# A change to a kernel

A Trainium2 kernel in raw Bass. Each change is traced through the code before it is run; then its result is given, and at the end why.

## The inputs

The reference program's inputs, by name, type and shape:

~~~text
x: float32 [32, 32, 512]
condB_coeff: float32 [32]
itok_B_0_15: int32 [32]
mask_Bx4096x4096_ik1: int32 [32, 512, 512]
L0_cond_W: float32 [512, 512]
L0_cond_b: float32 [512]
L1_cond_weights: float32 [16, 32, 32]
~~~

## The kernel

This version passes the check below.

~~~python
from contextlib import ExitStack
import concourse.bass as bass
from concourse import mybir
F32 = mybir.dt.float32
I32 = mybir.dt.int32
ALU = mybir.AluOpType
ACT = mybir.ActivationFunctionType
AX_X = mybir.AxisListType.X
P = 128
def cond_resid_kernel(
    nc: bass.Bass,
    x: bass.AP,
    coeff: bass.AP,
    cond: bass.AP,
    mask: bass.AP,
    W: bass.AP,
    bias: bass.AP,
    weights: bass.AP,
    out: bass.AP,
):
    B, S, D = x.shape
    NCOND, C, _ = weights.shape
    T = D // P
    BG = P // S
    G = B // BG
    SLOTS = 2 * BG
    EARLY = 3
    LAST = G - 1
    HALF = D // 2
    PIECES = [(2, 0, 2 * D), (2, 2 * D, 4 * D),
              (3, 0, 2 * D), (3, 2 * D, 3 * D), (3, 3 * D, 3 * D + HALF), (3, 3 * D + HALF, 4 * D)]
    assert S == C == 32 and T == BG == 4 and G % 2 == 0 and B * S == 2 * T * P and 2 * NCOND == C
    x_v = x.rearrange("b s d -> (b s) d").rearrange("(n p r) d -> n p (r d)", n=2, r=T)
    out_v = out.rearrange("(g b) s d -> g (b s) d", b=BG)
    mask_v = mask.rearrange("b (p t) o -> b p (t o)", p=P)
    w_v = W.rearrange("(p q) i -> p q i", q=T)
    cw_v = weights.rearrange("n c d -> n (c d)")
    with ExitStack() as ctx:
        def sb(name, shape, dt=F32):
            return ctx.enter_context(nc.sbuf_tensor(name, shape, dt))
        def pb(name, shape):
            return ctx.enter_context(nc.psum_tensor(name, shape, F32))
        def sem(name):
            return ctx.enter_context(nc.semaphore(name))
        raw = sb("raw", [P, SLOTS, T * D], I32)
        sgn = sb("sgn", [P, SLOTS, T * D])
        x_in = sgn[:, SLOTS - 2:SLOTS, :]
        xT = sb("xT", [P, T, B * S])
        x1 = sb("x1", [P, SLOTS, D])
        w_in = x1[:, 0:T, :]
        cw = x1[0:NCOND, T:T + C * C // D, :].rearrange("n a e -> n (a e)")
        y = sb("y", [P, G, D])
        wT = sb("wT", [P, T * D])
        w2 = sb("w2", [P, B, C])
        w2r = sb("w2r", [P, G, BG * C + 1])
        ident = sb("ident", [P, P])
        ident_c = sb("ident_c", [P, C])
        kq = sb("kq", [P, 1])
        ones = sb("ones", [C, P])
        row = sb("row", [1, 2 * B])
        cond_row = sb("cond_row", [1, B], I32)
        wrap = sb("wrap", [1, 2 * B])
        bias_row = sb("bias_row", [1, D])
        bias_all = sb("bias_all", [P, D])
        twice_c = sb("twice_c", [P, B])
        minus_c = sb("minus_c", [P, B])
        onehot = sb("onehot", [NCOND, T, B])
        acc = [pb(f"acc{n}", [P, D]) for n in range(BG)]
        mix = [pb(f"mix{n}", [P, D]) for n in range(2)]
        gat = [pb(f"gat{n}", [P, D]) for n in range(2)]
        xtr = [[mix[1], acc[0], acc[1], acc[2]], [mix[1], gat[0], gat[1], mix[0]]]
        mask_landed = [sem(f"mask_landed{n}") for n in range(SLOTS)]
        piece_landed = [sem(f"piece_landed{n}") for n in range(len(PIECES))]
        w_landed = sem("w_landed")
        x_landed = [sem(f"x_landed{n}") for n in range(2)]
        small_landed = sem("small_landed")
        cw_landed = sem("cw_landed")
        ident_zero = sem("ident_zero")
        ident_ready = sem("ident_ready")
        kq_ready = sem("kq_ready")
        ones_ready = sem("ones_ready")
        table_step = sem("table_step")
        row_ready = sem("row_ready")
        bc_done = sem("bc_done")
        bias_done = sem("bias_done")
        bias_ready = sem("bias_ready")
        coeff_ready = sem("coeff_ready")
        onehot_ready = sem("onehot_ready")
        gather_done = sem("gather_done")
        w2_turned = sem("w2_turned")
        w2_ready = sem("w2_ready")
        colsum_done = sem("colsum_done")
        colsum_ready = sem("colsum_ready")
        wT_done = sem("wT_done")
        wT_act = sem("wT_act")
        wT_dve = sem("wT_dve")
        xtr_done = sem("xtr_done")
        xT_act = sem("xT_act")
        xT_dve = sem("xT_dve")
        signs = sem("signs")
        signs_act = sem("signs_act")
        acc_done = sem("acc_done")
        x1_ready = sem("x1_ready")
        mix_done = sem("mix_done")
        y_ready = sem("y_ready")
        stored = sem("stored")
        last_stored = sem("last_stored")
        block = ctx.enter_context(nc.Block())
        @block.sync
        def _(sp):
            def load_mask(b):
                if b >= SLOTS:
                    sp.wait_ge(signs, b - SLOTS + 1)
                sp.dma_start(raw[:, b % SLOTS, :], mask_v[b, :, :]).then_inc(mask_landed[b % SLOTS], 16)
            def store(g):
                sp.wait_ge(y_ready, g + 1)
                sp.dma_start(out_v[g, :, :], y[:, g, :]).then_inc(stored, 16)
            sp.dma_start(w_in, w_v).then_inc(w_landed, 16)
            sp.dma_start(x_in[:, 0, :], x_v[0, :, :]).then_inc(x_landed[0], 16)
            for b in range(B - 2):
                load_mask(b)
                if b == 2:
                    sp.dma_start(x_in[:, 1, :], x_v[1, :, :]).then_inc(x_landed[1], 16)
                g = (b - 2 * SLOTS - BG + 1) // BG
                if b % BG == BG - 1 and 0 <= g < EARLY:
                    store(g)
            for n, (j, lo, hi) in enumerate(PIECES):
                sp.wait_ge(signs, B - SLOTS - BG + j + 1)
                sp.dma_start(raw[:, BG + j, lo:hi], mask_v[BG * LAST + j, :, lo:hi]).then_inc(piece_landed[n], 16)
            for g in range(EARLY, LAST):
                store(g)
            sp.wait_ge(y_ready, LAST + 1)
            sp.dma_start(out_v[LAST, 0:P - S, :], y[0:P - S, LAST, :]).then_inc(last_stored, 16)
            sp.wait_ge(y_ready, LAST + 2)
            sp.dma_start(out_v[LAST, P - S:P, 0:HALF], y[P - S:P, LAST, 0:HALF]).then_inc(last_stored, 16)
            sp.wait_ge(last_stored, 48)
            sp.wait_ge(stored, 16 * LAST)
        @block.gpsimd
        def _(pool):
            nc.gpsimd.memset(ident[:, :], 0.0).then_inc(ident_zero, 1)
            pool.wait_ge(ident_zero, 1)
            nc.gpsimd.affine_select(out=ident[:, :], in_=ident[:, :], compare_op=ALU.not_equal, fill=1.0,
                                    base=0, pattern=[[-1, P]], channel_multiplier=1).then_inc(ident_ready, 1)
            nc.gpsimd.iota(kq[:, :], [[0, 1]], base=0, channel_multiplier=1,
                           allow_small_or_imprecise_dtypes=True).then_inc(kq_ready, 1)
            pool.wait_ge(table_step, 1)
            pool.wait_ge(w2_turned, 2)
            nc.gpsimd.tensor_tensor(
                w2r[:, :, 0:BG * C].rearrange("p g (b d) -> p g b d", b=BG),
                w2[:, :, :].rearrange("p (g b) d -> p g b d", b=BG),
                ident_c[:, :].unsqueeze(1).unsqueeze(1).to_broadcast([P, G, BG, C]),
                ALU.add).then_inc(w2_ready, 1)
        @block.scalar
        def _(act):
            act.dma_start(cond_row[:, :], cond.unsqueeze(0)).then_inc(small_landed, 16)
            act.dma_start(row[:, B:2 * B], coeff.unsqueeze(0)).then_inc(small_landed, 16)
            act.dma_start(bias_row[:, :], bias.unsqueeze(0)).then_inc(small_landed, 16)
            act.dma_start(cw, cw_v).then_inc(cw_landed, 16)
            for t in range(0, T, 2):
                act.wait_ge(wT_done, t + 1)
                nc.scalar.activation(wT[:, D * t:D * t + D], acc[t][:, :], ACT.Copy).then_inc(wT_act, 1)
            def copy_x(n, t):
                act.wait_ge(xtr_done, T * n + t + 1)
                nc.scalar.activation(xT[:, t, D * n:D * n + D], xtr[n][t][:, :], ACT.Copy).then_inc(xT_act, 1)
            copy_x(0, 0)
            copy_x(0, 2)
            act.wait_ge(bias_done, 1)
            nc.scalar.activation(bias_all[:, :], mix[0][:, :], ACT.Copy).then_inc(bias_ready, 1)
            def evacuate(b):
                g, j = b // BG, b % BG
                act.wait_ge(acc_done, b + 1)
                if j == 0 and g >= 2:
                    act.wait_ge(mix_done, g - 1)
                nc.scalar.activation(x1[:, b % SLOTS, :], acc[j][:, :], ACT.Copy).then_inc(x1_ready, 1)
            def convert_piece(n, lo, hi):
                j = PIECES[n][0]
                b = BG * LAST + j
                act.wait_ge(piece_landed[n], 16)
                act.wait_ge(acc_done, b - SLOTS + 1)
                nc.scalar.activation(sgn[:, BG + j, lo:hi], raw[:, BG + j, lo:hi], ACT.Identity,
                                     bias=minus_c[:, b:b + 1], scale=twice_c[:, b:b + 1]).then_inc(signs_act, 1)
            for b in range(3):
                evacuate(b)
            copy_x(1, 0)
            copy_x(1, 2)
            for b in range(3, B - 3):
                evacuate(b)
            convert_piece(0, 0, 2 * D)
            evacuate(B - 3)
            convert_piece(2, 0, D)
            convert_piece(4, 3 * D, 3 * D + HALF)
            evacuate(B - 2)
            act.wait_ge(acc_done, B)
            nc.scalar.activation(x1[:, SLOTS - 1, 0:HALF], acc[3][:, 0:HALF], ACT.Copy).then_inc(x1_ready, 1)
            act.wait_ge(acc_done, B + 1)
            nc.scalar.activation(x1[:, SLOTS - 1, HALF:D], gat[0][:, 0:HALF], ACT.Copy).then_inc(x1_ready, 1)
            act.wait_ge(y_ready, LAST + 3)
            act.dma_start(out_v[LAST, P - S:P, HALF:D], y[P - S:P, LAST, HALF:D]).then_inc(last_stored, 16)
        @block.vector
        def _(dve):
            nc.vector.memset(ones[:, :], 1.0).then_inc(ones_ready, 1)
            dve.wait_ge(ident_ready, 1)
            nc.vector.tensor_reduce(ident_c[:, :], ident[:, :].rearrange("p (k c) -> p c k", c=C),
                                    AX_X, ALU.add).then_inc(table_step, 1)
            dve.wait_ge(small_landed, 48)
            nc.vector.tensor_scalar(wrap[:, 0:B], cond_row[:, :], 0.0, float(NCOND), ALU.is_lt, ALU.mult)\
                .then_inc(table_step, 1)
            dve.wait_ge(table_step, 2)
            nc.vector.tensor_tensor(wrap[:, B:2 * B], cond_row[:, :], wrap[:, 0:B], ALU.add)\
                .then_inc(table_step, 1)
            dve.wait_ge(table_step, 3)
            nc.vector.tensor_scalar(row[:, 0:B], wrap[:, B:2 * B], 0.0, float(NCOND - 1), ALU.max, ALU.min)\
                .then_inc(row_ready, 1)
            def copy_w(t):
                dve.wait_ge(wT_done, t + 1)
                nc.vector.tensor_copy(wT[:, D * t:D * t + D], acc[t][:, :]).then_inc(wT_dve, 1)
            copy_w(1)
            dve.wait_ge(bc_done, 1)
            dve.wait_ge(kq_ready, 1)
            nc.vector.tensor_scalar(onehot[:, :, :], mix[0][0:NCOND, 0:B].unsqueeze(1).to_broadcast([NCOND, T, B]),
                                    kq[0:NCOND, 0:1], None, ALU.is_equal).then_inc(onehot_ready, 1)
            nc.vector.tensor_scalar(twice_c[:, :], mix[0][:, B:2 * B], 2.0, None, ALU.mult).then_inc(coeff_ready, 1)
            nc.vector.tensor_scalar(minus_c[:, :], mix[0][:, B:2 * B], -1.0, None, ALU.mult).then_inc(coeff_ready, 1)
            copy_w(3)
            def copy_x(n, t):
                dve.wait_ge(xtr_done, T * n + t + 1)
                nc.vector.tensor_copy(xT[:, t, D * n:D * n + D], xtr[n][t][:, :]).then_inc(xT_dve, 1)
            copy_x(0, 1)
            copy_x(0, 3)
            def convert(b):
                dve.wait_ge(mask_landed[b % SLOTS], 16 * (b // SLOTS) + 16)
                if b >= SLOTS:
                    dve.wait_ge(acc_done, b - SLOTS + 1)
                elif b >= SLOTS - 2:
                    dve.wait_ge(xtr_done, T * (b - SLOTS + 3))
                nc.vector.tensor_scalar(sgn[:, b % SLOTS, :], raw[:, b % SLOTS, :], twice_c[:, b:b + 1],
                                        minus_c[:, b:b + 1], ALU.mult, ALU.add).then_inc(signs, 1)
            def convert_piece(n, lo, hi):
                j = PIECES[n][0]
                b = BG * LAST + j
                dve.wait_ge(piece_landed[n], 16)
                dve.wait_ge(acc_done, b - SLOTS + 1)
                nc.vector.tensor_scalar(sgn[:, BG + j, lo:hi], raw[:, BG + j, lo:hi], twice_c[:, b:b + 1],
                                        minus_c[:, b:b + 1], ALU.mult, ALU.add).then_inc(signs, 1)
            def turn_weights(n):
                dve.wait_ge(gather_done, 1)
                nc.vector.transpose(
                    w2[:, :, n * NCOND:n * NCOND + NCOND].rearrange("p b d -> p d b"),
                    gat[n][:, :].rearrange("p (d c) -> p d c", c=C)).then_inc(w2_turned, 1)
            def finish(g, bank, p0, p1, lo, hi):
                nc.vector.scalar_tensor_tensor(y[p0:p1, g, lo:hi], bias_all[p0:p1, lo:hi],
                                               w2r[p0:p1, g, BG * C:BG * C + 1], bank,
                                               ALU.mult, ALU.add).then_inc(y_ready, 1)
            dve.wait_ge(coeff_ready, 2)
            for b in range(3):
                convert(b)
            turn_weights(0)
            turn_weights(1)
            convert(3)
            copy_x(1, 1)
            copy_x(1, 3)
            for b in range(4, 2 * BG):
                convert(b)
            dve.wait_ge(colsum_done, 1)
            nc.vector.tensor_copy(w2r[:, :, BG * C:BG * C + 1], gat[0][:, 0:G].unsqueeze(2)).then_inc(colsum_ready, 1)
            dve.wait_ge(colsum_ready, 1)
            dve.wait_ge(bias_ready, 1)
            for g in range(LAST):
                dve.wait_ge(mix_done, g + 1)
                finish(g, mix[g % 2][:, :], 0, P, 0, D)
                if g < LAST - 2:
                    for j in range(BG):
                        convert(BG * g + 2 * BG + j)
                elif g == LAST - 2:
                    convert(B - 4)
                    convert(B - 3)
                    convert_piece(1, 2 * D, 4 * D)
                    convert_piece(2, D, 2 * D)
                    convert_piece(3, 2 * D, 3 * D)
                    convert_piece(5, 3 * D + HALF, 4 * D)
            dve.wait_ge(mix_done, G)
            finish(LAST, mix[1][0:P - S, :], 0, P - S, 0, D)
            dve.wait_ge(mix_done, G + 1)
            finish(LAST, acc[0][P - S:P, 0:HALF], P - S, P, 0, HALF)
            dve.wait_ge(mix_done, G + 2)
            finish(LAST, acc[1][P - S:P, 0:HALF], P - S, P, HALF, D)
        @block.tensor
        def _(pe):
            def transpose_w(t):
                for q in range(T):
                    to = acc[t][:, :].rearrange("p (a q) -> p q a", q=T)[:, q, :]
                    block_w = w_in[:, q, :].rearrange("p (a t) -> p t a", t=T)[:, t, :]
                    if q == t:
                        nc.tensor.matmul(to, block_w, ident[:, :], start=True, stop=False)
                        last = nc.tensor.matmul(to, ident[:, :], ident[:, :], start=False, stop=True)
                    else:
                        last = nc.tensor.transpose(to, block_w, ident[:, :])
                last.then_inc(wT_done, 1)
            pe.wait_ge(ident_ready, 1)
            pe.wait_ge(w_landed, 16)
            transpose_w(0)
            transpose_w(1)
            pe.wait_ge(ones_ready, 1)
            pe.wait_ge(row_ready, 1)
            nc.tensor.matmul(mix[0][:, 0:2 * B], ones[0:1, :], row[:, :], start=True, stop=True).then_inc(bc_done, 1)
            transpose_w(2)
            transpose_w(3)
            def transpose_x(n, t):
                for r in range(T):
                    last = nc.tensor.transpose(xtr[n][t][:, :].rearrange("p (i r) -> p r i", r=T)[:, r, :],
                                               x_in[:, n, D * r:D * r + D].rearrange("p (a t) -> p t a", t=T)[:, t, :],
                                               ident[:, :])
                last.then_inc(xtr_done, 1)
            pe.wait_ge(x_landed[0], 16)
            transpose_x(0, 0)
            pe.wait_ge(wT_act, 1)
            transpose_x(0, 1)
            pe.wait_ge(wT_dve, 1)
            transpose_x(0, 2)
            pe.wait_ge(wT_act, 2)
            transpose_x(0, 3)
            def x_of(g, j, t):
                n = S * (BG * g + j)
                return xT[:, t, n:n + S]
            def linear(g, j, bank, lo, w):
                for t in range(T):
                    nc.tensor.matmul(bank[S * t:S * t + S, 0:w], x_of(g, j, t), wT[:, D * t + lo:D * t + lo + w],
                                     start=True, stop=False)
            def signed(g, j, bank, t, lo, w):
                slot = (BG * g + j) % SLOTS
                return nc.tensor.matmul(bank[S * t:S * t + S, 0:w], x_of(g, j, t),
                                        sgn[:, slot, D * t + lo:D * t + lo + w], start=False, stop=True)
            def sample(g, j):
                b = BG * g + j
                if g > 0:
                    pe.wait_ge(x1_ready, b - BG + 1)
                linear(g, j, acc[j], 0, D)
                pe.wait_ge(signs, b + 1)
                for t in range(T):
                    last = signed(g, j, acc[j], t, 0, D)
                last.then_inc(acc_done, 1)
            def second(bank, g, j, lo, w):
                return nc.tensor.matmul(bank[S * j:S * j + S, 0:w], w2r[:, g, C * j:C * j + C],
                                        x1[:, (BG * g + j) % SLOTS, lo:lo + w], start=True, stop=True)
            def second_stage(g):
                pe.wait_ge(x1_ready, BG * g + BG)
                if g >= 2:
                    pe.wait_ge(y_ready, g - 1)
                for j in range(BG):
                    last = second(mix[g % 2], g, j, 0, D)
                last.then_inc(mix_done, 1)
            pe.wait_ge(wT_dve, 2)
            pe.wait_ge(xT_act, 2)
            pe.wait_ge(xT_dve, 2)
            linear(0, 0, acc[0], 0, D)
            pe.wait_ge(coeff_ready, 2)
            nc.tensor.matmul(mix[0][:, :], ones[0:1, :], bias_row[:, :], start=True, stop=True).then_inc(bias_done, 1)
            pe.wait_ge(signs, 1)
            for t in range(T):
                last = signed(0, 0, acc[0], t, 0, D)
            last.then_inc(acc_done, 1)
            pe.wait_ge(onehot_ready, 1)
            pe.wait_ge(cw_landed, 16)
            for n in range(2):
                last = nc.tensor.matmul(
                    gat[n][:, :], onehot[:, :, :].rearrange("n t b -> n (t b)"),
                    cw.rearrange("n (c d) -> n d c", c=C)[:, n * NCOND:n * NCOND + NCOND, :],
                    start=True, stop=True)
            last.then_inc(gather_done, 1)
            sample(0, 1)
            sample(0, 2)
            pe.wait_ge(x_landed[1], 16)
            transpose_x(1, 0)
            pe.wait_ge(w2_turned, 2)
            transpose_x(1, 1)
            transpose_x(1, 2)
            pe.wait_ge(bias_ready, 1)
            transpose_x(1, 3)
            sample(0, 3)
            for j in range(BG - 1):
                sample(1, j)
            pe.wait_ge(w2_ready, 1)
            pe.wait_ge(xT_act, 4)
            pe.wait_ge(xT_dve, 4)
            for g in range(G):
                last = nc.tensor.matmul(gat[0][:, g:g + 1], w2r[0:C, g, 0:BG * C], ones[0:C, 0:1],
                                        start=True, stop=True)
            last.then_inc(colsum_done, 1)
            second_stage(0)
            sample(1, BG - 1)
            for g in range(2, G):
                sample(g, 0)
                second_stage(g - 1)
                for j in range(1, BG if g < LAST else 2):
                    sample(g, j)
            halves = [(acc[3], 0), (gat[0], HALF)]
            pe.wait_ge(x1_ready, B - BG)
            linear(LAST, 2, acc[2], 0, D)
            for bank, lo in halves:
                linear(LAST, 3, bank, lo, HALF)
            pe.wait_ge(signs_act, 1)
            for t in range(2):
                signed(LAST, 2, acc[2], t, 0, D)
            pe.wait_ge(signs, B - 1)
            for t in range(2, T):
                last = signed(LAST, 2, acc[2], t, 0, D)
            last.then_inc(acc_done, 1)
            pe.wait_ge(signs_act, 2)
            pe.wait_ge(signs, B + 1)
            for bank, lo in halves:
                for t in range(3):
                    signed(LAST, 3, bank, t, lo, HALF)
            pe.wait_ge(signs_act, 3)
            signed(LAST, 3, acc[3], 3, 0, HALF).then_inc(acc_done, 1)
            pe.wait_ge(signs, B + 2)
            signed(LAST, 3, gat[0], 3, HALF, HALF).then_inc(acc_done, 1)
            pe.wait_ge(x1_ready, B - 1)
            pe.wait_ge(y_ready, LAST - 1)
            for j in range(BG - 1):
                last = second(mix[1], LAST, j, 0, D)
            last.then_inc(mix_done, 1)
            for n, (bank, lo) in enumerate([(acc[0], 0), (acc[1], HALF)]):
                pe.wait_ge(x1_ready, B + n)
                second(bank, LAST, BG - 1, lo, HALF).then_inc(mix_done, 1)
_INS = ["x", "condB_coeff", "itok_B_0_15", "mask_Bx4096x4096_ik1", "L0_cond_W", "L0_cond_b", "L1_cond_weights"]
def kernel(**inputs):
    import numpy as _np
    import concourse.bacc as _bacc
    from concourse import mybir as _mybir
    from concourse.bass_utils import run_bass_kernel_spmd as _run
    nc = _bacc.Bacc("TRN2", target_bir_lowering=False, num_devices=1)
    arrays, args = {}, []
    for name in _INS:
        a = _np.ascontiguousarray(inputs[name])
        arrays[f"in_{name}_dram"] = a
        args.append(nc.dram_tensor(f"in_{name}_dram", a.shape, _mybir.dt.from_np(a.dtype), kind="ExternalInput").ap())
    out = nc.dram_tensor("out_dram", inputs["x"].shape, _mybir.dt.float32, kind="ExternalOutput").ap()
    cond_resid_kernel(nc, *args, out)
    r = _run(nc, [arrays], core_ids=[0])
    return r.results[0]["out_dram"]
~~~

## The check

Each version is built for the chip and then run in the instruction-level simulator with its race detector on. The run must end, and the outputs must be finite and agree with the reference within bounds. A version can fail by a data race, a semaphore race, a deadlock, NaN or inf, wrong values, a read of memory that it has not written, or a refusal by the build. The simulator fills memory that was never written with NaN and refuses most reads of bytes that still belong to an earlier tile.

## Change 1, to the kernel above

~~~diff
--- before.py
+++ after.py
@@ -27,11 +27,14 @@
     EARLY = 3
     LAST = G - 1
     HALF = D // 2
+    QUARTER = D // 4
+    FIRST_Z = B - 2
     PIECES = [(2, 0, 2 * D), (2, 2 * D, 4 * D),
               (3, 0, 2 * D), (3, 2 * D, 3 * D), (3, 3 * D, 3 * D + HALF), (3, 3 * D + HALF, 4 * D)]
     assert S == C == 32 and T == BG == 4 and G % 2 == 0 and B * S == 2 * T * P and 2 * NCOND == C
     x_v = x.rearrange("b s d -> (b s) d").rearrange("(n p r) d -> n p (r d)", n=2, r=T)
     out_v = out.rearrange("(g b) s d -> g (b s) d", b=BG)
+    quarters_v = out.rearrange("b s (q e) -> b q s e", q=4)
     mask_v = mask.rearrange("b (p t) o -> b p (t o)", p=P)
     w_v = W.rearrange("(p q) i -> p q i", q=T)
     cw_v = weights.rearrange("n c d -> n (c d)")
@@ -62,6 +65,9 @@
         wrap = sb("wrap", [1, 2 * B])
         bias_row = sb("bias_row", [1, D])
         bias_all = sb("bias_all", [P, D])
+        xn = sb("xn", [2 * C, D])
+        zT = sb("zT", [P, 2, T, C])
+        y_z = sb("y_z", [P, 2, QUARTER])
         twice_c = sb("twice_c", [P, B])
         minus_c = sb("minus_c", [P, B])
         onehot = sb("onehot", [NCOND, T, B])
@@ -105,6 +111,11 @@
         y_ready = sem("y_ready")
         stored = sem("stored")
         last_stored = sem("last_stored")
+        xn_landed = sem("xn_landed")
+        z_done = sem("z_done")
+        z_ready = sem("z_ready")
+        direct_done = sem("direct_done")
+        y_act = sem("y_act")
         block = ctx.enter_context(nc.Block())
         @block.sync
         def _(sp):
@@ -129,11 +140,12 @@
                 sp.dma_start(raw[:, BG + j, lo:hi], mask_v[BG * LAST + j, :, lo:hi]).then_inc(piece_landed[n], 16)
             for g in range(EARLY, LAST):
                 store(g)
+            sp.wait_ge(y_act, 2)
+            sp.dma_start(out_v[LAST, 0:2 * S, :], y[0:2 * S, LAST, :]).then_inc(last_stored, 16)
+            sp.dma_start(quarters_v[B - 2, :, :, :], y_z[:, 0, :]).then_inc(last_stored, 16)
             sp.wait_ge(y_ready, LAST + 1)
-            sp.dma_start(out_v[LAST, 0:P - S, :], y[0:P - S, LAST, :]).then_inc(last_stored, 16)
-            sp.wait_ge(y_ready, LAST + 2)
-            sp.dma_start(out_v[LAST, P - S:P, 0:HALF], y[P - S:P, LAST, 0:HALF]).then_inc(last_stored, 16)
-            sp.wait_ge(last_stored, 48)
+            sp.dma_start(quarters_v[B - 1, 2:4, :, :], y_z[2 * S:P, 1, :]).then_inc(last_stored, 16)
+            sp.wait_ge(last_stored, 64)
             sp.wait_ge(stored, 16 * LAST)
         @block.gpsimd
         def _(pool):
@@ -156,6 +168,7 @@
             act.dma_start(row[:, B:2 * B], coeff.unsqueeze(0)).then_inc(small_landed, 16)
             act.dma_start(bias_row[:, :], bias.unsqueeze(0)).then_inc(small_landed, 16)
             act.dma_start(cw, cw_v).then_inc(cw_landed, 16)
+            act.dma_start(xn[:, :], x.rearrange("b s d -> (b s) d")[S * FIRST_Z:S * B, :]).then_inc(xn_landed, 16)
             for t in range(0, T, 2):
                 act.wait_ge(wT_done, t + 1)
                 nc.scalar.activation(wT[:, D * t:D * t + D], acc[t][:, :], ACT.Copy).then_inc(wT_act, 1)
@@ -183,19 +196,24 @@
                 evacuate(b)
             copy_x(1, 0)
             copy_x(1, 2)
-            for b in range(3, B - 3):
+            for b in range(3, BG + 3):
+                evacuate(b)
+            act.wait_ge(z_done, 1)
+            nc.scalar.activation(zT[:, :, :, :].rearrange("p n t d -> p (n t d)"), gat[1][:, 0:2 * T * C], ACT.Copy)\
+                .then_inc(z_ready, 1)
+            for b in range(BG + 3, B - 3):
                 evacuate(b)
             convert_piece(0, 0, 2 * D)
             evacuate(B - 3)
-            convert_piece(2, 0, D)
+            act.wait_ge(direct_done, 1)
+            nc.scalar.activation(y_z[:, 0, :], gat[0][:, 0:QUARTER], ACT.Copy).then_inc(y_act, 1)
+            act.wait_ge(mix_done, G)
+            nc.scalar.activation(y[0:2 * S, LAST, :], mix[1][0:2 * S, :], ACT.Copy).then_inc(y_act, 1)
             convert_piece(4, 3 * D, 3 * D + HALF)
-            evacuate(B - 2)
-            act.wait_ge(acc_done, B)
-            nc.scalar.activation(x1[:, SLOTS - 1, 0:HALF], acc[3][:, 0:HALF], ACT.Copy).then_inc(x1_ready, 1)
-            act.wait_ge(acc_done, B + 1)
-            nc.scalar.activation(x1[:, SLOTS - 1, HALF:D], gat[0][:, 0:HALF], ACT.Copy).then_inc(x1_ready, 1)
-            act.wait_ge(y_ready, LAST + 3)
-            act.dma_start(out_v[LAST, P - S:P, HALF:D], y[P - S:P, LAST, HALF:D]).then_inc(last_stored, 16)
+            act.wait_ge(direct_done, 2)
+            nc.scalar.activation(y_z[0:2 * S, 1, :], gat[1][0:2 * S, 0:QUARTER], ACT.Copy).then_inc(y_act, 1)
+            act.wait_ge(y_act, 3)
+            act.dma_start(quarters_v[B - 1, 0:2, :, :], y_z[0:2 * S, 1, :]).then_inc(last_stored, 16)
         @block.vector
         def _(dve):
             nc.vector.memset(ones[:, :], 1.0).then_inc(ones_ready, 1)
@@ -275,15 +293,11 @@
                     convert(B - 4)
                     convert(B - 3)
                     convert_piece(1, 2 * D, 4 * D)
-                    convert_piece(2, D, 2 * D)
+                    convert_piece(2, 0, 2 * D)
                     convert_piece(3, 2 * D, 3 * D)
                     convert_piece(5, 3 * D + HALF, 4 * D)
-            dve.wait_ge(mix_done, G)
-            finish(LAST, mix[1][0:P - S, :], 0, P - S, 0, D)
-            dve.wait_ge(mix_done, G + 1)
-            finish(LAST, acc[0][P - S:P, 0:HALF], P - S, P, 0, HALF)
-            dve.wait_ge(mix_done, G + 2)
-            finish(LAST, acc[1][P - S:P, 0:HALF], P - S, P, HALF, D)
+            dve.wait_ge(direct_done, 3)
+            nc.vector.tensor_copy(y_z[2 * S:P, 1, :], gat[1][2 * S:P, 0:QUARTER]).then_inc(y_ready, 1)
         @block.tensor
         def _(pe):
             def transpose_w(t):
@@ -342,6 +356,16 @@
             def second(bank, g, j, lo, w):
                 return nc.tensor.matmul(bank[S * j:S * j + S, 0:w], w2r[:, g, C * j:C * j + C],
                                         x1[:, (BG * g + j) % SLOTS, lo:lo + w], start=True, stop=True)
+            def direct(n, t, values, quarters, start, stop):
+                for q in quarters:
+                    last = nc.tensor.matmul(gat[n][S * q:S * q + S, 0:QUARTER], zT[:, n, t, :],
+                                            values[:, D * t + QUARTER * q:D * t + QUARTER * q + QUARTER],
+                                            start=start, stop=stop)
+                return last
+            def spread_bias(bank, b, q, lo, w):
+                j = b % BG
+                nc.tensor.matmul(bank[S * q:S * q + S, 0:w], w2r[0:C, LAST, C * j:C * j + C],
+                                 bias_all[0:C, lo:lo + w], start=True, stop=False)
             def second_stage(g):
                 pe.wait_ge(x1_ready, BG * g + BG)
                 if g >= 2:
@@ -386,6 +410,15 @@
                 last = nc.tensor.matmul(gat[0][:, g:g + 1], w2r[0:C, g, 0:BG * C], ones[0:C, 0:1],
                                         start=True, stop=True)
             last.then_inc(colsum_done, 1)
+            pe.wait_ge(xn_landed, 16)
+            for n in range(2):
+                for t in range(T):
+                    k = C * n
+                    last = nc.tensor.matmul(
+                        gat[1][:, C * (T * n + t):C * (T * n + t) + C],
+                        xn[k:k + C, :].rearrange("c (a t) -> c t a", t=T)[:, t, :],
+                        w2r[k:k + C, LAST, C * (2 + n):C * (2 + n) + C], start=True, stop=True)
+            last.then_inc(z_done, 1)
             second_stage(0)
             sample(1, BG - 1)
             for g in range(2, G):
@@ -393,35 +426,41 @@
                 second_stage(g - 1)
                 for j in range(1, BG if g < LAST else 2):
                     sample(g, j)
-            halves = [(acc[3], 0), (gat[0], HALF)]
-            pe.wait_ge(x1_ready, B - BG)
-            linear(LAST, 2, acc[2], 0, D)
-            for bank, lo in halves:
-                linear(LAST, 3, bank, lo, HALF)
+                    if g == LAST - 2 and j == 1:
+                        pe.wait_ge(z_ready, 1)
+                        pe.wait_ge(colsum_ready, 1)
+                        for n in range(2):
+                            for q in range(4):
+                                spread_bias(gat[n], B - 2 + n, q, QUARTER * q, QUARTER)
+                    elif g == LAST - 2:
+                        direct(0, j - 2, wT, range(4), False, False)
+                        direct(0, j, wT, range(4), False, False)
+                    elif g == LAST - 1:
+                        direct(1, j - 1, wT, range(4), False, False)
+            direct(1, T - 1, wT, range(4), False, False)
+            pe.wait_ge(y_ready, LAST - 1)
+            for j in range(2):
+                spread_bias(mix[1], B - BG + j, j, 0, D)
             pe.wait_ge(signs_act, 1)
             for t in range(2):
-                signed(LAST, 2, acc[2], t, 0, D)
+                direct(0, t, sgn[:, SLOTS - 2, :], range(4), False, False)
             pe.wait_ge(signs, B - 1)
-            for t in range(2, T):
-                last = signed(LAST, 2, acc[2], t, 0, D)
-            last.then_inc(acc_done, 1)
+            direct(0, 2, sgn[:, SLOTS - 2, :], range(4), False, False)
+            direct(0, 3, sgn[:, SLOTS - 2, :], range(4), False, True).then_inc(direct_done, 1)
+            pe.wait_ge(x1_ready, B - 2)
+            for j in range(2):
+                last = nc.tensor.matmul(mix[1][S * j:S * j + S, :], w2r[:, LAST, C * j:C * j + C],
+                                        x1[:, BG + j, :], start=False, stop=True)
+            last.then_inc(mix_done, 1)
+            pe.wait_ge(signs, B)
+            for t in range(2):
+                direct(1, t, sgn[:, SLOTS - 1, :], range(4), False, False)
+            pe.wait_ge(signs, B + 1)
+            direct(1, 2, sgn[:, SLOTS - 1, :], range(4), False, False)
             pe.wait_ge(signs_act, 2)
-            pe.wait_ge(signs, B + 1)
-            for bank, lo in halves:
-                for t in range(3):
-                    signed(LAST, 3, bank, t, lo, HALF)
-            pe.wait_ge(signs_act, 3)
-            signed(LAST, 3, acc[3], 3, 0, HALF).then_inc(acc_done, 1)
+            direct(1, 3, sgn[:, SLOTS - 1, :], range(2), False, True).then_inc(direct_done, 1)
             pe.wait_ge(signs, B + 2)
-            signed(LAST, 3, gat[0], 3, HALF, HALF).then_inc(acc_done, 1)
-            pe.wait_ge(x1_ready, B - 1)
-            pe.wait_ge(y_ready, LAST - 1)
-            for j in range(BG - 1):
-                last = second(mix[1], LAST, j, 0, D)
-            last.then_inc(mix_done, 1)
-            for n, (bank, lo) in enumerate([(acc[0], 0), (acc[1], HALF)]):
-                pe.wait_ge(x1_ready, B + n)
-                second(bank, LAST, BG - 1, lo, HALF).then_inc(mix_done, 1)
+            direct(1, 3, sgn[:, SLOTS - 1, :], range(2, 4), False, True).then_inc(direct_done, 1)
 _INS = ["x", "condB_coeff", "itok_B_0_15", "mask_Bx4096x4096_ik1", "L0_cond_W", "L0_cond_b", "L1_cond_weights"]
 def kernel(**inputs):
     import numpy as _np
~~~

### Trace

1. Hunks in order.
   - Constants: `QUARTER`, `FIRST_Z` and the view `quarters_v`.
   - Buffers: `xn`, `zT`, `y_z`.
   - Semaphores: `xn_landed`, `z_done`, `z_ready`, `direct_done`, `y_act`.
   - SP tail: three stores, and `last_stored` 64.
   - ACT: an `xn` load, a `zT` copy out of `gat[1]`, and a new tail using `gat[0]`, `mix[1]`, `gat[1]`.
   - DVE: piece 2 is converted whole, and the three last `finish` calls become one `tensor_copy`.
   - PE: z matmuls into `gat[1]`, `spread_bias`/`direct` into `gat[0]`, `gat[1]`, `mix[1]`, and a new tail.

2. Sizes. S=C=32, T=BG=4, so D=512, B=32, G=8, LAST=7, SLOTS=8, NCOND=16, QUARTER=128, FIRST_Z=30. Bytes per partition are raw and sgn 131072, xT, x1 and y 49152, wT 8192, w2 4096, w2r 4128, bias_row and bias_all 4096, the remaining old buffers about 2600, and the new ones 2048+1024+1024. The total is near 207.4 thousand against about 212,800, a margin of about 5.4 KB. PSUM stays at eight banks.

3. Is the algebra right? The old path gives w2rᵀ·(Σ_t x·(wT+sgn)) + colsum·bias. The new one forms zT = xᵀ·w2r: lhsT is `xn[k:k+C]` viewed `"c (a t) -> c t a"`, so i = 4a+t, the same split as `xT` and as mask `(p t)`. `xn` rows 0-31 are sample 30 and rows 32-63 sample 31; `C * (2 + n)` selects j=2,3 of group 7. `w2r` partitions 32-63 hold a copy of the same weights, because `onehot` repeats over t. Both residuals stay, in `wT` and in `w2r`. `spread_bias` contracts C rows once, as colsum did. The values agree.

4. z writes to `gat[1]`. Earlier readers are `turn_weights(1)` (PE waited `w2_turned, 2`) and ACT's `copy_x(1, 2)` (`pe.wait_ge(xT_act, 4)`). `w2_ready` covers `w2r`, and `xn_landed` 16 covers `xn`. Columns run C*(4n+t), 0 to 255, each `start=True` with nothing accumulated, so clearing bits loses no data. ACT waits `z_done, 1` and copies 256 columns to `zT`, which has 2·4·32=256.

5. Do the z matmuls collide among themselves? n=0 uses array rows 0-31 and n=1 rows 32-63, both into all quadrants of `gat[1]`, with no wait between t=3 of n=0 and t=0 of n=1. The Trainium skill's PSUM page warns that two TensorE writes from different row tiles into one bank and quadrant can raise a collision on the chip. The columns are disjoint (96-127 and 128-159), and both come from one engine in program order, so no byte is contested. Whether the simulator models this hazard is not visible. This is the main residual risk.

6. First use of the accumulators, at g=5, j=1. Before spreading, `z_ready` protects `gat[1]` and `colsum_ready` protects `gat[0]`. `bias_ready` was waited on before `transpose_x(1, 3)`. `spread_bias` opens each quadrant q with `start=True`, columns 0:128. Then g=5 j=2 gives direct(0,0),(0,2) and j=3 gives (0,1),(0,3); g=6 j=1..3 gives (1,0),(1,1),(1,2); after the loop comes (1,3). Each wT block is used exactly once. No other matmul touches these banks in between, so no bits are cleared.

7. ACT order against PE early on. ACT evacuates 3..6, then waits `z_done`. Evacuate(6) needs `acc_done` 7 from sample(1,2), which PE issues before z. After z, second_stage(0) needs `x1_ready` 4, already supplied. No cycle. ACT then does 7..28, piece 0 and 29; `x1_ready` ends at 30.

8. DVE counts. convert 0..27 happens by the end of g=4, giving `signs` 28. At g=5 convert 28 and 29 give 30, piece 1 gives 31, piece 2 gives 32, piece 3 gives 33 and piece 5 gives 34. Slot reuse waits `acc_done` 23 and 24, long satisfied. ACT's piece 0 makes `signs_act` 1 and piece 4 makes 2. Every column of slots 6 and 7 is converted once: ACT no longer does the first part of piece 2, and DVE now does 0:2D.

9. PE tail. `y_ready` 6 means finish(5) has read `mix[1]`, so spreading samples 28 and 29 there is safe. direct(0,0..1) waits `signs_act` 1 and t=2,3 waits `signs` 31. `direct_done` becomes 1. `x1_ready` 30 covers slots 4 and 5 of `x1`, and `mix_done` goes 7 to 8 = G. direct(1,0..1) waits `signs` 32 and t=2 waits 33. t=3 with q=0,1 reads 3D..3D+256, exactly piece 4, under `signs_act` 2. t=3 with q=2,3 reads piece 5 under `signs` 34. All correspond.

10. Does the ACT tail deadlock? It waits `direct_done` 1 before converting piece 4, and PE reaches 1 without piece 4. It waits `mix_done` 8, which needs evacuate(29), already earlier on ACT. Then piece 4 releases `direct_done` 2. DVE waits 3, which needs its own earlier piece 5. The chain closes. Removed evacuations 30 and 31 have no remaining waiter: the largest `x1_ready` wait is 30 and the largest `acc_done` wait is 30.

11. `gat[1]` overlap: ACT reads partitions 0:64 after `direct_done` 2 while PE writes 64:128, and DVE later reads 64:128. The bank is shared but the quadrants differ, and the PSUM page measures different quadrants of one bank as clean. Pending groups are per quadrant, with q=0,1 already stopped.

12. Stores. `y_act` 2 covers `y_z[:, 0, :]` and `y[0:64, 7]`. `y_ready` is 7 from finishes plus 1 from the copy, so 8 = LAST+1 guards `y_z[64:128, 1]`. ACT's `y_act` 3 guards `y_z[0:64, 1]`. Four stores add 64. The quarter view puts partition 32q+s at row s, column 128q+e, matching `gat[n][S*q...]`. The output side is [4,32,128] and the source [128,128], with equal element counts in equal order. The SBUF side steps partitions in dim 0 only. Whether the builder demands equal shapes is not shown, though the DMA page describes copies whose sides are split differently.

13. Operands: fp32 throughout, lhsT and rhs start at the same partition (0 or 32), outputs start at 32q, and the DVE copy takes one PSUM input. All are legal.

14. No certain fault is found. The riskiest accesses are the z matmuls from two row tiles into `gat[1]`, whose bytes stay apart by columns C*(T*n+t) and whose reader is closed by `act.wait_ge(z_done, 1)`. Next comes the unequal-shape store. The forecast is a pass.

Verdict before the run: it passes the check (chance of passing: 76 in 100).

### Result

The version failed with a data race.

~~~text
PsumBankConflict: PSUM bank conflict (core 0): PE WRITE(gat1) and the earlier PE WRITE(gat1) both use PSUM bank 7, partitions 0-31, and nothing orders them: the earlier instruction is PE instruction #124 and engine PE is only synchronized with PE instructions through #80. PSUM collision: two Tensor Engine matmuls from different row tiles (stationary operands at SBUF partitions 0 and 32, tiling mode 32x128) write the same PSUM bank quadrant (partitions 0-127 and 0-127) without ordering. The PE array runs different row tiles of one tiling mode concurrently; on trn2 this is NRT error 1004 (PSUM_COLLISION) at 4 or more fp32 columns per matmul and silently wrong sums at 1-2 columns.
Prior Instruction I-559 :  PE Matmult out=[dt.float32@gat1_set+96:[[512, 128], [1, 32]]] in=[dt.float32@w2r_set+967:[[1032, 32], [1, 32]], dt.float32@xn_set+3:[[512, 32], [4, 128]]] start_tensor_calc=True stop_tensor_calc=True tile_size=(32, 128) tile_position=(0, 0) 
Current Instruction I-560 :  PE Matmult out=[dt.float32@gat1_set+128:[[512, 128], [1, 32]]] in=[dt.float32@w2r_set+34023:[[1032, 32], [1, 32]], dt.float32@xn_set+16384:[[512, 32], [4, 128]]] start_tensor_calc=True stop_tensor_calc=True tile_size=(32, 128) tile_position=(32, 0) 
~~~

## Trying a fix

Step 5 named this hazard as the main residual risk. I-559 is n=0, t=3 (columns from 96, row tile 0); I-560 is n=1, t=0 (columns from 128, row tile 32). A completion wait between them is missing, and disjoint columns do not replace it.

~~~diff
--- before.py
+++ after.py
@@ -199,5 +199,5 @@
             for b in range(3, BG + 3):
                 evacuate(b)
-            act.wait_ge(z_done, 1)
+            act.wait_ge(z_done, 2)
             nc.scalar.activation(zT[:, :, :, :].rearrange("p n t d -> p (n t d)"), gat[1][:, 0:2 * T * C], ACT.Copy)\
                 .then_inc(z_ready, 1)
@@ -413,4 +413,6 @@
             pe.wait_ge(xn_landed, 16)
             for n in range(2):
+                if n == 1:
+                    pe.wait_ge(z_done, 1)
                 for t in range(T):
                     k = C * n
@@ -419,5 +421,5 @@
                         xn[k:k + C, :].rearrange("c (a t) -> c t a", t=T)[:, t, :],
                         w2r[k:k + C, LAST, C * (2 + n):C * (2 + n) + C], start=True, stop=True)
-            last.then_inc(z_done, 1)
+                last.then_inc(z_done, 1)
             second_stage(0)
             sample(1, BG - 1)
~~~

The last n=0 matmul raises z_done to 1, and PE waits for that before the first matmul at partition 32. The n=1 group raises it to 2, which ACT now needs before copying all 256 columns. No wait cycle and no storage is added. Later spread_bias writes follow z_ready. The remaining risk is a fault later in the new PE tail, which the stopped run never reached; the stores were at least accepted by the build. Chance of passing: 86 in 100.

The patched version passed the check.

The run confirms that the added wait removes the reported conflict and that nothing later in the program fails this check; it was not run on a chip. The patch cures the fault. It gives up the overlap of the two z groups, since PE now waits for the last n=0 matmul. Sending the n=1 products to `mix[1]`, whose earlier reader `pe.wait_ge(xT_act, 4)` covers, would also separate them, but needs a second copy on ACT.

## Why change 1 failed

The rule that decides is on the Trainium skill's PSUM page: TensorE writes from different row tiles of one tiling mode must not meet unordered in one bank and quadrant, whatever columns they write.

Before the change, each matmul with fewer than 128 contraction rows started its operands at partition 0, so `gat[1]` never met a second row tile. A chip would be harmed: that page measured error 1004 at four or more fp32 columns, and these matmuls have 32.

The trace in hindsight. Step 5 went wrong. It named the exact pair and the page's warning, then set the warning aside: "The columns are disjoint (96-127 and 128-159), and both come from one engine in program order, so no byte is contested." Two things were assumed: that a collision needs shared bytes, and that program order on PE keeps row tiles from running at once. The PSUM page rejects the first by counting bank × quadrant. On the second, it says software must order different row tiles; the TensorE page shows such matmuls overlapping, with starts about 4 ns apart.

The check's text names data races without mentioning PSUM bank conflicts, so it did not settle whether the simulator models this one. The fault itself could still be read from the printed `k = C * n` and the loop without a wait.

Step 14 repeats the error by closing the risk with `act.wait_ge(z_done, 1)`, which orders only the ACT reader, not PE against PE. Step 13's operand legality holds but says nothing about concurrency. The recounts of space in step 2, of `signs` in step 8 and of `mix_done` in step 9 hold. The unequal-shape stores of step 12 also stand in the patched version, which passed.

To carry over. When a change adds matmuls with a contraction of fewer than 128 rows, list the start partition of their operands: two different starts in one tiling mode writing one PSUM bank and quadrant need a wait or an explicit drain between them, whatever columns they write.
